# A change to a kernel

A Trainium2 kernel in raw Bass for eight cores. Each change is traced through the code before it is run; then its result is given, and at the end why.

## The inputs

From the reference program:

~~~python
kernel_name = 'mk_seq_postln_d1_jaxref_2048_fbcebd'
def setup_inputs(seed: int = 0):
    np.random.seed(seed)
    _w = jnp.asarray
    def _L0_attn_setup():
        import jax, jax.numpy as jnp
        import numpy as np
        D_MODEL = 2048
        N_HEADS = 16
        HEAD_DIM = D_MODEL // N_HEADS
        NEG_BIG = -1e+30
        key = jax.random.key(seed)
        ks = jax.random.split(key, 9)
        B, T = (2, 2048)
        s_in = 1.0 / np.sqrt(D_MODEL)
        s_hd = 1.0 / np.sqrt(D_MODEL)
        return {'q_input': jax.random.normal(ks[0], (B, T, D_MODEL), dtype=jnp.float32), 'Wq': jax.random.normal(ks[1], (D_MODEL, D_MODEL), dtype=jnp.float32) * s_in, 'bq': jnp.zeros((D_MODEL,), dtype=jnp.float32), 'Wk': jax.random.normal(ks[2], (HEAD_DIM, D_MODEL), dtype=jnp.float32) * s_in, 'bk': jnp.zeros((HEAD_DIM,), dtype=jnp.float32), 'Wv': jax.random.normal(ks[3], (HEAD_DIM, D_MODEL), dtype=jnp.float32) * s_in, 'bv': jnp.zeros((HEAD_DIM,), dtype=jnp.float32), 'Wo': jax.random.normal(ks[4], (D_MODEL, D_MODEL), dtype=jnp.float32) * s_hd, 'bo': jnp.zeros((D_MODEL,), dtype=jnp.float32)}
    _L0_attn_in = _L0_attn_setup()
    def _L0_ffn_setup():
        import jax, jax.numpy as jnp
        import numpy as np
        B, S, D, H = (4, 2048, 2048, 8192)
        def fwht(x):
            orig_shape = x.shape
            n = orig_shape[-1]
            x = x.reshape(-1, n)
            h = 1
            while h < n:
                xb = x.reshape(-1, n // (2 * h), 2, h)
                a = xb[:, :, 0, :]
                b = xb[:, :, 1, :]
                x = jnp.stack([a + b, a - b], axis=2).reshape(-1, n)
                h *= 2
            scale = jnp.asarray(1.0 / np.sqrt(n), dtype=x.dtype)
            return (x * scale).reshape(orig_shape)
        key = jax.random.key(seed)
        kx, k1, k2, k3 = jax.random.split(key, 4)
        x = jax.random.normal(kx, (B, S, D), dtype=jnp.float32)
        W1 = jax.random.normal(k1, (H, D), dtype=jnp.float32) * (1.0 / np.sqrt(D))
        W2 = jax.random.normal(k2, (D, H), dtype=jnp.float32) * (1.0 / np.sqrt(H))
        W3 = jax.random.normal(k3, (H, D), dtype=jnp.float32) * (1.0 / np.sqrt(D))
        return {'x': x, 'W1': W1, 'W2': W2, 'W3': W3}
    _L0_ffn_in = _L0_ffn_setup()
    _d = {
        "L0_attn_q_input": _L0_attn_in["q_input"],
        "L0_attn_Wq": _L0_attn_in["Wq"],
        "L0_attn_bq": _L0_attn_in["bq"],
        "L0_attn_Wk": _L0_attn_in["Wk"],
        "L0_attn_bk": _L0_attn_in["bk"],
        "L0_attn_Wv": _L0_attn_in["Wv"],
        "L0_attn_bv": _L0_attn_in["bv"],
        "L0_attn_Wo": _L0_attn_in["Wo"],
        "L0_attn_bo": _L0_attn_in["bo"],
        "L0_ffn_W1": _L0_ffn_in["W1"],
        "L0_ffn_W2": _L0_ffn_in["W2"],
        "L0_ffn_W3": _L0_ffn_in["W3"],
    }
    _x0 = _d["L0_attn_q_input"]
    _d["L0_attn_q_input"] = jax.random.normal(jax.random.fold_in(jax.random.key(seed), 1), (2, 4096, 2048), dtype=_x0.dtype)
    del _x0
    return _d
~~~

## The kernel

This version passes the check below. Parts that the changes do not touch are left out, as marked.

~~~python
import contextlib
import numpy as np
import ml_dtypes
import concourse.bass as bass
import concourse.mybir as mybir
from concourse.bass_utils import run_bass_kernel_spmd
F32 = mybir.dt.float32
BF16 = mybir.dt.bfloat16
U8 = mybir.dt.uint8
AF = mybir.ActivationFunctionType
AX = mybir.AxisListType
B, T, D, HN, HD, HF = 2, 4096, 2048, 16, 128, 8192
DC = D // 128
J = 8
NG = 4
SC = float(1.0 / np.sqrt(128.0))
FW = float(1.0 / np.sqrt(8192.0))
NEG = -1.0e30
EPS_LN = 1.0e-5
def build_program():
    nc = bass.Bass("TRN2", target_bir_lowering=False)
    XBT = nc.dram_tensor("XBT", [D, T], BF16, kind="ExternalInput")
    XTOWN = nc.dram_tensor("XTOWN", [128, DC * 1024], BF16, kind="ExternalInput")
    XOWN = nc.dram_tensor("XOWN", [1024, D], F32, kind="ExternalInput")
    WQS = nc.dram_tensor("WQS", [4, 128, 16 * 512], BF16, kind="ExternalInput")
    WKS = nc.dram_tensor("WKS", [128, DC * 128], BF16, kind="ExternalInput")
    WVS = nc.dram_tensor("WVS", [128, DC * 128], BF16, kind="ExternalInput")
    WOS = nc.dram_tensor("WOS", [4, 128, 16 * 512], BF16, kind="ExternalInput")
    W1S = nc.dram_tensor("W1S", [64, 128, DC * 128], BF16, kind="ExternalInput")
    W3S = nc.dram_tensor("W3S", [64, 128, DC * 128], BF16, kind="ExternalInput")
    W2T = nc.dram_tensor("W2T", [HF, D], BF16, kind="ExternalInput")
    BQC = nc.dram_tensor("BQC", [128, 16], F32, kind="ExternalInput")
    BKC = nc.dram_tensor("BKC", [128, 1], F32, kind="ExternalInput")
    BVC = nc.dram_tensor("BVC", [128, 1], F32, kind="ExternalInput")
    BOR = nc.dram_tensor("BOR", [1, D], F32, kind="ExternalInput")
    CONSTI = nc.dram_tensor("CONSTI", [128, 448], BF16, kind="ExternalInput")
    MASKI = nc.dram_tensor("MASKI", [128, 2048], F32, kind="ExternalInput")
    EPSI = nc.dram_tensor("EPSI", [128, 2], F32, kind="ExternalInput")
    OUT = nc.dram_tensor("OUT", [J, 128, D], F32, kind="ExternalOutput")
    W2P = nc.dram_tensor("W2P", [2, 64, 128, 1024], BF16)
    X1S = nc.dram_tensor("X1S", [J, 128, D], F32)
    stack = contextlib.ExitStack()
    with stack:
        ent = stack.enter_context
        def sem(name):
            return ent(nc.semaphore(name))
        GA = ent(nc.sbuf_tensor("GA", [128, 196608], U8))
        CB = ent(nc.sbuf_tensor("CB", [128, 448], BF16))
        BQ = ent(nc.sbuf_tensor("BQ", [128, 16], F32))
        BK = ent(nc.sbuf_tensor("BK", [128, 1], F32))
        BV = ent(nc.sbuf_tensor("BV", [128, 1], F32))
        BO2 = ent(nc.sbuf_tensor("BO2", [1, 2 * D], BF16))
        RR = ent(nc.sbuf_tensor("RR", [1, 1024], F32))
        RB2 = ent(nc.sbuf_tensor("RB2", [1, 1024], BF16))
        LNS = ent(nc.sbuf_tensor("LNS", [128, 64], F32))
        EPSB = ent(nc.sbuf_tensor("EPSB", [128, 2], F32))
        pb = [ent(nc.psum_tensor("pb%d" % i, [128, 512], F32)) for i in range(8)]
        dCB = sem("dCB")
        dMask = sem("dMask")
        dBQ = sem("dBQ")
        dEPS = sem("dEPS")
        dBK = sem("dBK")
        dBV = sem("dBV")
# ... lines 64 to 80 left out
        tK = sem("tK")
        tV = sem("tV")
        tVT = sem("tVT")
        tP0 = sem("tP0")
        tQ = sem("tQ")
        tQK = sem("tQK")
        tRS = sem("tRS")
        tRB = sem("tRB")
        tO = sem("tO")
        tXT = sem("tXT")
        tG = sem("tG")
        tL = sem("tL")
        tH = sem("tH")
        tDtau = sem("tDtau")
        tDend = sem("tDend")
        vBOd = sem("vBOd")
        vBOc = sem("vBOc")
        vP0 = sem("vP0")
        vMask = sem("vMask")
        vPair = sem("vPair")
        vRS = sem("vRS")
        vRec = sem("vRec")
        vAT = sem("vAT")
        vO = sem("vO")
        vBN = sem("vBN")
        vAggr = sem("vAggr")
        vMR = sem("vMR")
        vNB = sem("vNB")
        vXC = sem("vXC")
# ... lines 110 to 115 left out
        sQ = sem("sQ")
        sE = sem("sE")
        sLn = sem("sLn")
        sRs = sem("sRs")
# ... lines 120 to 123 left out
        sHid = sem("sHid")
        block = ent(nc.Block())
        GB = GA.bitcast(BF16)
        GF = GA.bitcast(F32)
        def vb(off, n):
            return GB[:, off // 2: off // 2 + n]
        def vf(off, n):
            return GF[:, off // 4: off // 4 + n]
        O_R = 0
        O_XTB = 0
        O_WQ = 0
        O_HID = 0
        O_KT = 65536
        O_VP = 73728
        O_MASK = 81920
        O_PB = 90112
        O_RECB = 98304
        O_VT = 102400
        O_P0 = 104448
        O_S1 = 104448
        O_KSQ = 120832
        O_B = 131072
        O_C = 163840
        R = vf(O_R, J * D)
        kT = vb(O_KT, 4096)
        vP = vb(O_VP, 4096)
        maskP = vf(O_MASK, 2048)
        pbuf = [vb(O_PB + i * 1024, 512) for i in range(8)]
        recB = [vf(O_RECB + i * 2048, 512) for i in range(2)]
        vTs = [vb(O_VT + i * 1024, 512) for i in range(2)]
        qT = vb(O_B, DC * 1024)
        woB = [vb(O_B + i * 16384, 8192) for i in range(2)]
        x1T = vb(O_B, DC * 1024)
        S1g = vf(O_B, 4 * D)
        xTown = vb(O_C, DC * 1024)
        attnT = vb(O_C, DC * 1024)
        hid = vb(O_HID, 64 * 1024)
        S1 = [vf(O_S1 + i * 8192, 2048) for i in range(2)]
        p0_wi = [vb(O_P0 + k * 4096, 2048) for k in range(2)]
        p0_st = [vb(O_P0 + 8192 + k * 4096, 2048) for k in range(2)]
        wkB = vb(O_B, 2048)
        wvB = vb(O_B + 4096, 2048)
        xtb = [vb(O_XTB + i * 16384, 8192) for i in range(2)]
        wqb = [vb(O_WQ + i * 16384, 8192) for i in range(2)]
        x1tm = [vb(O_KSQ + i * 4096, 2048) for i in range(2)]
        w1b = [vb(O_C + i * 4096, 2048) for i in range(2)]
        w3b = [vb(O_C + 8192 + i * 4096, 2048) for i in range(2)]
        silu = [vf(O_C + 16384 + i * 4096, 1024) for i in range(2)]
        hbuf = [vb(O_C + 24576 + i * 2048, 1024) for i in range(2)]
        NW2 = 4
        w2pb = [vb(O_C + i * 2048, 1024) for i in range(NW2)]
        x1rl = [vf(O_C + 8192 + i * 4096, 1024) for i in range(2)]
        outst = [vf(O_C + 16384 + i * 8192, 2048) for i in range(2)]
        IDN = CB[:, 0:128]
        H128 = CB[:, 128:256]
        H64 = CB[0:64, 256:320]
        H64B = CB[64:128, 256:320]
        ONEC = CB[:, 320:321]
        ONER = CB[0:1, 320:448]
        NU = J * NG
        NP0 = 64
        P0U = 16
        def n_exp(k, g):
            return NG * 4 * (k * (k + 1) // 2) + g * 4 * (k + 1)
        N_EXP = n_exp(J, 0)
        E_SW = n_exp(P0U // NG, P0U % NG)
        def score_bank(n):
            return (0, 1)[n % 2] if n < E_SW else (0, 1, 6, 7)[(n - E_SW) % 4]
        def tensor(e):
            def mm(out, lhsT, rhs, start, stop, tp=None):
                if tp is None:
                    return e.matmul(out, lhsT, rhs, start=start, stop=stop,
                                    skip_group_check=True)
                return e.matmul(out, lhsT, rhs, start=start, stop=stop,
                                skip_group_check=True, tile_position=tp)
            def p0_step(j):
                if j >= NP0:
                    return
                wi = p0_wi[j % 2]
                e.wait_ge(dP0in[j % 2], 32 * (j // 2 + 1))
                for q4 in range(4):
                    ps = pb[6 + q4 % 2]
                    if q4 < 2:
                        if j > 0:
                            e.wait_ge(vP0 if j % 2 == 0 else sP0, 4 * ((j - 1) // 2) + q4 + 3)
                    else:
                        e.wait_ge(sP0 if j % 2 == 0 else vP0, 4 * (j // 2) + q4 - 1)
                    mm(ps[0:64, :], H64, wi[0:64, q4 * 512:q4 * 512 + 512], True, True, tp=(0, 0))
                    mm(ps[64:128, :], H64B, wi[64:128, q4 * 512:q4 * 512 + 512], True, True,
                       tp=(64, 64)).then_inc(tP0, 1)
            j0 = 0
            e.wait_ge(dCB, 16)
            e.wait_ge(dWK, 16)
            e.wait_ge(dWV, 16)
            for blk in range(8):
# ... lines 219 to 232 left out
                for st in range(4):
                    sig = blk * 4 + st
                    if sig >= 2:
                        e.wait_ge(sVT, sig - 1)
                    mm(pb[4 + st % 2][:, 0:128], vTs[sl][:, st * 128:st * 128 + 128], IDN,
                       True, True).then_inc(tVT, 1)
                p0_step(j0)
                p0_step(j0 + 1)
# ... lines 241 to 244 left out
            for oq in range(4):
                sl = oq % 2
                e.wait_ge(dWQ[sl], 16 * (oq // 2 + 1))
                for ot in range(4):
# ... lines 249 to 252 left out
                    for c in range(DC):
                        for th in range(2):
                            m = mm(pb[bset + th][:],
                                   wqb[sl][:, c * 512 + ot * 128:c * 512 + ot * 128 + 128],
                                   xTown[:, c * 1024 + th * 512:c * 1024 + th * 512 + 512],
                                   c == 0, c == DC - 1)
                    m.then_inc(tQ, 1)
                    p0_step(j0)
                    j0 += 1
            qT3 = qT.rearrange("p (h x) -> p h x", x=1024)
            e.wait_ge(sVT, 32)
            e.wait_ge(sQ, 32)
            n = 0
            pair = 0
            def rb(u):
                e.wait_ge(vRS, 4 * u + 2)
                if u > 0:
                    e.wait_ge(vRec, u)
                mm(pb[5][:], ONER, RB2[0:1, 0:512], True, False)
                e.wait_ge(vRS, 4 * u + 4)
                mm(pb[5][:], ONER, RB2[0:1, 512:1024], False, True).then_inc(tRB, 1)
            for k in range(J):
                for g in range(NG):
                    u = k * NG + g
                    ntile = 4 * (k + 1)
                    n0 = n_exp(k, g)
                    def av(it):
                        nn = n0 + it
                        if it == 0 and u >= 2:
                            e.wait_ge(vAT, u - 1)
                        e.wait_ge(sE, nn + 1)
                        mm(pb[2 + g % 2][:], vP[:, it * 128:it * 128 + 128], pbuf[nn % 6],
                           it == 0, it == ntile - 1)
                        if it % 2 == 1:
                            p = nn // 2
                            e.wait_ge(vPair, p + 1)
                            if it == 1 and u > 0:
                                e.wait_ge(vRS, 4 * (u - 1) + 1)
                            mm(pb[4][0:1, :], ONEC, pbuf[6 + p % 2], it == 1,
                               it == ntile - 1).then_inc(tRS, 1)
                    for it in range(ntile):
                        nn = n0 + it
                        if nn < E_SW:
                            if nn >= 2:
                                e.wait_ge(sE, nn - 1)
                        elif nn - E_SW in (2, 3):
                            e.wait_ge(vP0, 4 * NP0 // 2)
                        elif nn - E_SW < 2:
                            e.wait_ge(sE, nn - 1)
                        else:
                            e.wait_ge(sE, nn - 3)
                        mm(pb[score_bank(nn)][:], kT[:, it * 128:it * 128 + 128],
                           qT3[:, 4 * g:4 * g + 4, k * 128:k * 128 + 128],
                           True, True).then_inc(tQK, 1)
                        if it == 2 and u > 0:
                            rb(u - 1)
                        if it >= 2:
                            av(it - 2)
                    av(ntile - 2)
                    av(ntile - 1)
                    p0_step(j0)
                    p0_step(j0 + 1)
                    j0 += 2
            rb(NU - 1)
            e.wait_ge(vAT, NU)
            e.wait_ge(vBOc, 4)
            for oc in range(4):
                sl = oc % 2
                e.wait_ge(dWO[sl], 16 * (oc // 2 + 1))
                for k in range(J):
                    c = oc * J + k
                    po = pb[k % 6]
                    if k >= 6:
                        e.wait_ge(vO, c - 5)
                    elif oc > 0:
                        e.wait_ge(vO, (oc - 1) * J + (k + 6 if k < 2 else k) + 1)
                    for h in range(HN):
                        mm(po[:], attnT[:, h * 1024 + k * 128:h * 1024 + k * 128 + 128],
                           woB[sl][:, h * 512:h * 512 + 512], h == 0, False)
                    mm(po[:], ONER, BO2[0:1, oc * 512:oc * 512 + 512], False, False)
                    mm(po[:], ONER, BO2[0:1, 2048 + oc * 512:2048 + oc * 512 + 512],
                       False, True).then_inc(tO, 1)
            for k in range(J):
                for c4 in range(4):
# ... lines 337 to 350 left out
                    m.then_inc(tXT, 1)
            def h128(tau):
                sl = tau % 2
                for th in range(2):
                    e.wait_ge(vHM, 2 * tau + th + 1)
                    mm(pb[4 * sl + th][:], H128, hbuf[sl][:, th * 512:th * 512 + 512],
                       True, True).then_inc(tH, 1)
            e.wait_ge(sXT, 4 * J)
            for tau in range(64):
# ... lines 360 to 385 left out
            for tg in range(2):
                for dh in range(2):
                    ps_ = 2 * tg + dh
                    for tau in range(64):
                        t = ps_ * 64 + tau
                        e.wait_ge(dW2[t % NW2], 16 * (t // NW2 + 1))
                        for tt in range(4):
# ... lines 393 to 400 left out
                            if tau == 63:
                                m.then_inc(tDend, 1)
                            elif tt == 3:
                                m.then_inc(tDtau, 1)
        def vector(e):
            def p0_step(j):
                if j >= NP0 or j % 2 == 0:
                    return
                for q4 in range(4):
                    e.wait_ge(tP0, 4 * j + q4 + 1)
                    if q4 == 0 and j >= 2:
                        e.wait_ge(dP0out[1], 32 * (j // 2))
                    e.tensor_copy(p0_st[1][:, q4 * 512:q4 * 512 + 512],
                                  pb[6 + q4 % 2][:]).then_inc(vP0, 1)
            e.wait_ge(dBOh, 16)
            for cc in range(4):
                sl = slice(cc * 512, cc * 512 + 512)
                e.wait_ge(dBOr, 16 * (cc + 1))
                if cc > 0:
                    e.wait_ge(vBOc, cc)
                e.tensor_sub(RR[0:1, 512:1024], RR[0:1, 0:512], BO2[0:1, sl]).then_inc(vBOd, 1)
                e.wait_ge(vBOd, cc + 1)
                e.tensor_copy(BO2[0:1, 2048 + cc * 512:2048 + cc * 512 + 512],
                              RR[0:1, 512:1024]).then_inc(vBOc, 1)
            j0 = 0
            for _ in range(16 + 16):
                p0_step(j0)
                j0 += 1
            attn4 = attnT.rearrange("p (h x) -> p h x", x=1024)
            def fin(u):
                k, g = u // NG, u % NG
                e.wait_ge(tRB, u + 1)
                if u >= 2:
                    e.wait_ge(vAT, u - 1)
                e.reciprocal(recB[u % 2], pb[5][:]).then_inc(vRec, 1)
                e.wait_ge(vRec, u + 1)
                if u == 0:
                    e.wait_ge(tQ, 16)
                e.tensor_mul(attn4[:, 4 * g:4 * g + 4, k * 128:k * 128 + 128],
                             pb[2 + g % 2][:], recB[u % 2]).then_inc(vAT, 1)
            e.wait_ge(dMask, 16)
            e.wait_ge(vBOc, 4)
            for k in range(J):
                for g in range(NG):
                    u = k * NG + g
                    ntile = 4 * (k + 1)
                    n0 = n_exp(k, g)
                    def pair_of(it):
                        p = (n0 + it) // 2
                        e.wait_ge(sE, n0 + it + 1)
                        if p >= 2:
                            e.wait_ge(tRS, p - 1)
                        e.tensor_add(pbuf[6 + p % 2], pbuf[(n0 + it - 1) % 6],
                                     pbuf[(n0 + it) % 6]).then_inc(vPair, 1)
                    for it in range(ntile):
                        if it >= 4 * k:
                            q4 = it - 4 * k
                            e.wait_ge(tQK, n0 + it + 1)
                            b = score_bank(n0 + it)
                            e.tensor_add(pb[b][:], pb[b][:],
                                         maskP[:, q4 * 512:q4 * 512 + 512]).then_inc(vMask, 1)
                        if it == 2 and u > 0:
                            fin(u - 1)
                        if it >= 2 and (it - 2) % 2 == 1:
                            pair_of(it - 2)
                    pair_of(ntile - 1)
                    e.wait_ge(tRS, n_exp(k, g) // 2 + ntile // 2)
                    e.tensor_scalar_add(RR[0:1, 0:512], pb[4][0:1, :], 1e-30).then_inc(vRS, 1)
                    e.wait_ge(vRS, 4 * u + 1)
                    if u > 0:
                        e.wait_ge(tRB, u)
                    e.tensor_copy(RB2[0:1, 0:512], RR[0:1, 0:512]).then_inc(vRS, 1)
                    e.wait_ge(vRS, 4 * u + 2)
                    e.tensor_sub(RR[0:1, 512:1024], RR[0:1, 0:512], RB2[0:1, 0:512]).then_inc(vRS, 1)
                    e.wait_ge(vRS, 4 * u + 3)
                    e.tensor_copy(RB2[0:1, 512:1024], RR[0:1, 512:1024]).then_inc(vRS, 1)
                    p0_step(j0)
                    p0_step(j0 + 1)
                    j0 += 2
            fin(NU - 1)
            e.wait_ge(dR, 16)
            for oc in range(4):
                for k in range(J):
                    e.wait_ge(tO, oc * J + k + 1)
                    e.tensor_add(R[:, k * 2048 + oc * 512:k * 2048 + oc * 512 + 512],
                                 pb[k % 6][:],
                                 R[:, k * 2048 + oc * 512:k * 2048 + oc * 512 + 512]).then_inc(vO, 1)
            def stats(x, i):
                st = LNS[:, (i % 2) * 32:(i % 2) * 32 + 32]
                for cc in range(4):
                    e.bn_stats(st[:, cc * 6:cc * 6 + 6],
                               x[:, cc * 512:cc * 512 + 512]).then_inc(vBN, 1)
                e.wait_ge(vBN, 4 * i + 4)
                e.bn_aggr(st[:, 24:26], st[:, 0:24]).then_inc(vAggr, 1)
                e.wait_ge(sRs, i + 1)
                e.tensor_mul(st[:, 28:29], st[:, 24:25], st[:, 27:28]).then_inc(vMR, 1)
                e.wait_ge(vMR, i + 1)
                e.tensor_scalar_mul(st[:, 29:30], st[:, 28:29], -1.0).then_inc(vNB, 1)
# ... lines 499 to 534 left out
        def scalar(e):
            def p0_step(j):
                if j >= NP0 or j % 2 == 1:
                    return
                for q4 in range(4):
                    e.wait_ge(tP0, 4 * j + q4 + 1)
                    if q4 == 0 and j >= 2:
                        e.wait_ge(dP0out[0], 32 * (j // 2))
                    e.copy(p0_st[0][:, q4 * 512:q4 * 512 + 512],
                           pb[6 + q4 % 2][:]).then_inc(sP0, 1)
            j0 = 0
            e.wait_ge(dBK, 16)
            e.wait_ge(dBV, 16)
            for blk in range(8):
                sl = blk % 2
                e.wait_ge(tK, blk + 1)
                e.activation(kT[:, blk * 512:blk * 512 + 512], pb[sl][:], AF.Identity,
                             bias=BK[:]).then_inc(sK, 1)
                e.wait_ge(tV, blk + 1)
                if blk >= 2:
                    e.wait_ge(tVT, 4 * (blk - 1))
                e.activation(vTs[sl], pb[2 + sl][:], AF.Identity, bias=BV[:]).then_inc(sV, 1)
                for st in range(4):
                    sig = blk * 4 + st
                    e.wait_ge(tVT, sig + 1)
                    e.copy(vP[:, sig * 128:sig * 128 + 128],
                           pb[4 + st % 2][:, 0:128]).then_inc(sVT, 1)
                p0_step(j0)
                p0_step(j0 + 1)
                j0 += 2
            e.wait_ge(dBQ, 16)
            for h in range(HN):
                bset = 0 if h % 2 == 0 else 2
                e.wait_ge(tQ, h + 1)
                for th in range(2):
                    e.activation(qT[:, h * 1024 + th * 512:h * 1024 + th * 512 + 512],
                                 pb[bset + th][:], AF.Identity, bias=BQ[:, h:h + 1]).then_inc(sQ, 1)
                p0_step(j0)
                j0 += 1
            nmask = 0
            for k in range(J):
                for g in range(NG):
                    ntile = 4 * (k + 1)
                    n0 = n_exp(k, g)
                    for it in range(ntile):
                        nn = n0 + it
                        if it >= 4 * k:
                            nmask += 1
                            e.wait_ge(vMask, nmask)
                        else:
                            e.wait_ge(tQK, nn + 1)
                        if nn >= 6:
                            e.wait_ge(tRS, nn // 2 - 2)
                        e.activation(pbuf[nn % 6], pb[score_bank(nn)][:], AF.Exp,
                                     scale=SC).then_inc(sE, 1)
                    p0_step(j0)
                    p0_step(j0 + 1)
                    j0 += 2
            def rstd(i):
                st = LNS[:, (i % 2) * 32:(i % 2) * 32 + 32]
                e.wait_ge(vAggr, i + 1)
                e.activation(st[:, 26:27], st[:, 25:26], AF.Ln, bias=EPSB[:, 1:2]).then_inc(sLn, 1)
                e.wait_ge(sLn, i + 1)
                e.activation(st[:, 27:28], st[:, 26:27], AF.Exp, scale=-0.5).then_inc(sRs, 1)
                e.wait_ge(sRs, i + 1)
                e.wait_ge(vNB, i + 1)
                return st
            e.wait_ge(dEPS, 16)
            e.wait_ge(tO, 4 * J)
            e.wait_ge(dP0out[0], 32 * 32)
            e.wait_ge(dP0out[1], 32 * 32)
            for k in range(J):
# ... lines 607 to 614 left out
                if k >= 2:
                    e.wait_ge(tXT, 4 * (k - 1))
                e.copy(x1tm[k % 2][:, 0:1024], S1[k % 2][:, 0:1024]).then_inc(sXC, 1)
                for c4 in range(4):
                    e.wait_ge(tXT, 4 * k + c4 + 1)
                    dst = x1T.rearrange("p (c x) -> p c x", x=1024)[
                        :, c4 * 4:c4 * 4 + 4, k * 128:k * 128 + 128]
                    e.copy(dst, pb[4 + c4 % 2][:].rearrange("p (c x) -> p c x", x=128)).then_inc(sXT, 1)
            def hid_out(tau):
                sl = tau % 2
                for th in range(2):
                    e.wait_ge(tH, 2 * tau + th + 1)
                    e.activation(hid[:, tau * 1024 + th * 512:tau * 1024 + th * 512 + 512],
                                 pb[4 * sl + th][:], AF.Identity, scale=FW).then_inc(sHid, 1)
# ... lines 629 to 641 left out
            for tg in range(2):
                for tt in range(4):
# ... lines 644 to 648 left out
                    e.activation(outst[m % 2], S1g[:, tt * 2048:tt * 2048 + 2048], AF.Identity,
                                 bias=st[:, 29:30], scale=st[:, 27:28]).then_inc(sNM, 1)
        def gpsimd(e):
            srcs = W2T.rearrange("(a i) d -> i a d", i=128)
            def p0_step(j):
                if j >= NP0:
                    return
                wi = p0_wi[j % 2]
                if j >= 2:
                    e.wait_ge(tP0, 4 * (j - 1))
                e.dma_start(wi[0:64, :], srcs[2 * j]).then_inc(dP0in[j % 2], 16)
                e.dma_start(wi[64:128, :], srcs[2 * j + 1]).then_inc(dP0in[j % 2], 16)
# ... lines 661 to 684 left out
            for u in range(NU):
                p0_step(j0)
                p0_step(j0 + 1)
                j0 += 2
            e.wait_ge(vAT, NU)
            for oc in range(4):
                sl = oc % 2
# ... lines 692 to 719 left out
            for i in range(2):
                e.wait_ge(dOUT[i], 64)
        def sync(e):
            dsts = W2P.rearrange("a t i d -> i t a d", i=128)
            def p0_step(j):
                if j >= NP0:
                    return
                stb = p0_st[j % 2]
                sA = stb[0:64, :].rearrange("p (a d) -> p a d", a=2)
                sB = stb[64:128, :].rearrange("p (a d) -> p a d", a=2)
                e.wait_ge(sP0 if j % 2 == 0 else vP0, 4 * (j // 2) + 4)
                e.dma_start(dsts[2 * j], sA).then_inc(dP0out[j % 2], 16)
                e.dma_start(dsts[2 * j + 1], sB).then_inc(dP0out[j % 2], 16)
            e.dma_start(CB[:], CONSTI[:]).then_inc(dCB, 16)
            e.dma_start(maskP, MASKI[:]).then_inc(dMask, 16)
            e.dma_start(BQ[:], BQC[:]).then_inc(dBQ, 16)
            e.dma_start(EPSB[:], EPSI[:]).then_inc(dEPS, 16)
            e.dma_start(BK[:], BKC[:]).then_inc(dBK, 16)
            e.dma_start(BV[:], BVC[:]).then_inc(dBV, 16)
            for cc in range(4):
                if cc > 0:
                    e.wait_ge(vBOd, cc)
                e.dma_start(RR[0:1, 0:512], BOR[0:1, cc * 512:cc * 512 + 512]).then_inc(dBOr, 16)
            for j in range(32):
                p0_step(j)
# ... lines 745 to 773 left out
def _host_inputs(inputs):
# ... lines 775 to 787 left out
    C = np.ascontiguousarray
    bfc = ml_dtypes.bfloat16
    WQS = C(Wq.reshape(4, 512, 16, 128).transpose(0, 3, 2, 1)).reshape(4, 128, 16 * 512).astype(bfc)
    WOS = C(Wo.reshape(4, 512, 16, 128).transpose(0, 3, 2, 1)).reshape(4, 128, 16 * 512).astype(bfc)
    WKS = C(Wk.reshape(128, 16, 128).transpose(2, 1, 0)).reshape(128, 16 * 128).astype(bfc)
    WVS = C(Wv.reshape(128, 16, 128).transpose(2, 1, 0)).reshape(128, 16 * 128).astype(bfc)
    W1S = C(W1.reshape(64, 128, 16, 128).transpose(0, 3, 2, 1)).reshape(64, 128, 2048).astype(bfc)
    W3S = C(W3.reshape(64, 128, 16, 128).transpose(0, 3, 2, 1)).reshape(64, 128, 2048).astype(bfc)
    W2Tc = C(W2.T).astype(bfc)
    BQCa = C(bq.reshape(16, 128).T)
    BKCa = C(bk.reshape(128, 1))
    BVCa = C(bv.reshape(128, 1))
    BORa = C(bo.reshape(1, D))
    bf = ml_dtypes.bfloat16
    CONST = np.zeros((128, 448), dtype=bf)
    CONST[:, 0:128] = np.eye(128, dtype=bf)
    def hadamard(n):
        M = np.array([[1.0]], dtype=np.float32)
        while M.shape[0] < n:
            M = np.block([[M, M], [M, -M]])
        return M
    CONST[:, 128:256] = hadamard(128).astype(bf)
    CONST[0:64, 256:320] = hadamard(64).astype(bf)
    CONST[64:128, 256:320] = hadamard(64).astype(bf)
    CONST[:, 320:448] = np.ones((128, 128), dtype=bf)
    EPSIv = np.zeros((128, 2), dtype=f32)
    EPSIv[:, 0] = 1e-30
    EPSIv[:, 1] = EPS_LN
    in_maps = []
    for core in range(8):
        b, r = core // 4, core % 4
        xb = x[b]
        xbT = C(xb.T).astype(bfc)
        xown = C(xb.reshape(32, 128, D)[r::4].reshape(1024, D))
        xTown = C(xown.reshape(8, 128, 16, 128).transpose(3, 2, 0, 1)).reshape(128, 16 * 1024).astype(bfc)
        sp = np.arange(128)[:, None]
        tp = np.arange(128)[None, :]
        maskP = np.zeros((128, 2048), dtype=f32)
        for q in range(4):
            m = np.where(q * 128 + sp >= r * 128 + tp, NEG, 0.0).astype(f32)
            maskP[:, q * 512:(q + 1) * 512] = np.tile(m, (1, 4))
        in_maps.append({
            "XBT": xbT, "XTOWN": xTown, "XOWN": xown,
            "WQS": WQS, "WKS": WKS, "WVS": WVS, "WOS": WOS,
            "W1S": W1S, "W3S": W3S, "W2T": W2Tc,
            "BQC": BQCa, "BKC": BKCa, "BVC": BVCa, "BOR": BORa,
            "CONSTI": CONST, "MASKI": maskP,
            "EPSI": EPSIv,
        })
    return in_maps
def kernel(**inputs):
    in_maps = _host_inputs(inputs)
    nc = build_program()
    res = run_bass_kernel_spmd(nc, in_maps, core_ids=list(range(8)))
    out = np.empty((B, T, D), dtype=np.float32)
    for core in range(8):
        b, r = core // 4, core % 4
        o = np.asarray(res.results[core]["OUT"])
        for j in range(J):
            t0 = (4 * j + r) * 128
            out[b, t0:t0 + 128, :] = o[j]
    return out
~~~

## The check

Each version is built for the chip and then run in the instruction-level simulator with its race detector on. The run must end, and the outputs must be finite and agree with the reference within bounds. A version can fail by a data race, a semaphore race, a deadlock, NaN or inf, wrong values, a read of memory that it has not written, or a refusal by the build. The simulator fills memory that was never written with NaN and refuses most reads of bytes that still belong to an earlier tile. The race detector takes semaphore waits and drains, with what follows from them, as order. Queue order serves between TensorE's matmuls and transposes, except in the row-tile case below; on another engine it does not order a compute instruction's write after an earlier compute instruction's read, whatever the distance. It also counts as data races, when nothing orders them, two engines on one PSUM bank and 32-partition quadrant, reads included; two matmuls from different row tiles of one tiling mode into one bank and quadrant; and two Pool instructions in which different Q7 cores both read or both write the same 16 partitions, the cores being counted from each operand's start partition. A wait on an engine's compute instruction covers its earlier compute instructions. Most reads of SBUF or PSUM bytes last written under another tensor's name are refused, padding included.

## Change 1, to the kernel above

~~~diff
--- before.py
+++ after.py
@@ -34,7 +34,7 @@
     BVC = nc.dram_tensor("BVC", [128, 1], F32, kind="ExternalInput")
     BOR = nc.dram_tensor("BOR", [1, D], F32, kind="ExternalInput")
     CONSTI = nc.dram_tensor("CONSTI", [128, 448], BF16, kind="ExternalInput")
-    MASKI = nc.dram_tensor("MASKI", [128, 2048], F32, kind="ExternalInput")
+    MASKI = nc.dram_tensor("MASKI", [128, 128], F32, kind="ExternalInput")
     EPSI = nc.dram_tensor("EPSI", [128, 2], F32, kind="ExternalInput")
     OUT = nc.dram_tensor("OUT", [J, 128, D], F32, kind="ExternalOutput")
     W2P = nc.dram_tensor("W2P", [2, 64, 128, 1024], BF16)
@@ -51,10 +51,11 @@
         BV = ent(nc.sbuf_tensor("BV", [128, 1], F32))
         BO2 = ent(nc.sbuf_tensor("BO2", [1, 2 * D], BF16))
         RR = ent(nc.sbuf_tensor("RR", [1, 1024], F32))
-        RB2 = ent(nc.sbuf_tensor("RB2", [1, 1024], BF16))
+        RS = ent(nc.sbuf_tensor("RS", [128, 16], F32))
         LNS = ent(nc.sbuf_tensor("LNS", [128, 64], F32))
         EPSB = ent(nc.sbuf_tensor("EPSB", [128, 2], F32))
-        pb = [ent(nc.psum_tensor("pb%d" % i, [128, 512], F32)) for i in range(8)]
+        PS = ent(nc.psum_tensor("PS", [128, 4096], F32))
+        pb = [PS[:, i * 512:i * 512 + 512] for i in range(8)]
         dCB = sem("dCB")
         dMask = sem("dMask")
         dBQ = sem("dBQ")
@@ -84,8 +85,8 @@
         tP0 = sem("tP0")
         tQ = sem("tQ")
         tQK = sem("tQK")
-        tRS = sem("tRS")
-        tRB = sem("tRB")
+        tAV = sem("tAV")
+        tAT = sem("tAT")
         tO = sem("tO")
         tXT = sem("tXT")
         tG = sem("tG")
@@ -97,9 +98,10 @@
         vBOc = sem("vBOc")
         vP0 = sem("vP0")
         vMask = sem("vMask")
-        vPair = sem("vPair")
-        vRS = sem("vRS")
+        vInit = sem("vInit")
+        vSum = sem("vSum")
         vRec = sem("vRec")
+        vAN = sem("vAN")
         vAT = sem("vAT")
         vO = sem("vO")
         vBN = sem("vBN")
@@ -135,9 +137,10 @@
         O_HID = 0
         O_KT = 65536
         O_VP = 73728
-        O_MASK = 81920
-        O_PB = 90112
-        O_RECB = 98304
+        O_MASK = 82432
+        O_PB = 82944
+        O_PD = 89088
+        O_AN = 97280
         O_VT = 102400
         O_P0 = 104448
         O_S1 = 104448
@@ -146,10 +149,13 @@
         O_C = 163840
         R = vf(O_R, J * D)
         kT = vb(O_KT, 4096)
-        vP = vb(O_VP, 4096)
-        maskP = vf(O_MASK, 2048)
-        pbuf = [vb(O_PB + i * 1024, 512) for i in range(8)]
-        recB = [vf(O_RECB + i * 2048, 512) for i in range(2)]
+        VW = 136
+        vP = vb(O_VP, 32 * VW)
+        vP3 = vP.rearrange("p (s x) -> p s x", x=VW)
+        maskP = vf(O_MASK, 128)
+        pbuf = [vb(O_PB + i * 1024, 512) for i in range(6)]
+        pdiag = [vb(O_PD + i * 1024, 512) for i in range(8)]
+        attn = [vb(O_AN + i * 1024, 512) for i in range(2)]
         vTs = [vb(O_VT + i * 1024, 512) for i in range(2)]
         qT = vb(O_B, DC * 1024)
         woB = [vb(O_B + i * 16384, 8192) for i in range(2)]
@@ -178,17 +184,27 @@
         H128 = CB[:, 128:256]
         H64 = CB[0:64, 256:320]
         H64B = CB[64:128, 256:320]
-        ONEC = CB[:, 320:321]
         ONER = CB[0:1, 320:448]
         NU = J * NG
         NP0 = 64
         P0U = 16
         def n_exp(k, g):
             return NG * 4 * (k * (k + 1) // 2) + g * 4 * (k + 1)
-        N_EXP = n_exp(J, 0)
+        def n_full(k, g):
+            return n_exp(k, g) - 4 * (k * NG + g)
         E_SW = n_exp(P0U // NG, P0U % NG)
         def score_bank(n):
             return (0, 1)[n % 2] if n < E_SW else (0, 1, 6, 7)[(n - E_SW) % 4]
+        def p_tile(k, g, it):
+            if it < 4 * k:
+                return pbuf[(n_full(k, g) + it) % 6]
+            return pdiag[((k * NG + g) % 2) * 4 + it - 4 * k]
+        def cols(k, it):
+            return slice(max(0, it - 4 * k) * 32, 128)
+        def av_bank(u):
+            return 2 + 2 * (u % 2)
+        def heads(t):
+            return t.rearrange("p (h x) -> p h x", h=4)
         def tensor(e):
             def mm(out, lhsT, rhs, start, stop, tp=None):
                 if tp is None:
@@ -262,34 +278,28 @@
             qT3 = qT.rearrange("p (h x) -> p h x", x=1024)
             e.wait_ge(sVT, 32)
             e.wait_ge(sQ, 32)
-            n = 0
-            pair = 0
-            def rb(u):
-                e.wait_ge(vRS, 4 * u + 2)
-                if u > 0:
-                    e.wait_ge(vRec, u)
-                mm(pb[5][:], ONER, RB2[0:1, 0:512], True, False)
-                e.wait_ge(vRS, 4 * u + 4)
-                mm(pb[5][:], ONER, RB2[0:1, 512:1024], False, True).then_inc(tRB, 1)
+            e.wait_ge(vInit, 2)
+            def turn(u):
+                e.wait_ge(vAN, u + 1)
+                for j in range(4):
+                    m = mm(pb[av_bank(u)][:, j * 128:j * 128 + 128],
+                           attn[u % 2][:, j * 128:j * 128 + 128], IDN, True, True)
+                m.then_inc(tAT, 1)
             for k in range(J):
                 for g in range(NG):
                     u = k * NG + g
                     ntile = 4 * (k + 1)
                     n0 = n_exp(k, g)
                     def av(it):
-                        nn = n0 + it
                         if it == 0 and u >= 2:
                             e.wait_ge(vAT, u - 1)
-                        e.wait_ge(sE, nn + 1)
-                        mm(pb[2 + g % 2][:], vP[:, it * 128:it * 128 + 128], pbuf[nn % 6],
-                           it == 0, it == ntile - 1)
-                        if it % 2 == 1:
-                            p = nn // 2
-                            e.wait_ge(vPair, p + 1)
-                            if it == 1 and u > 0:
-                                e.wait_ge(vRS, 4 * (u - 1) + 1)
-                            mm(pb[4][0:1, :], ONEC, pbuf[6 + p % 2], it == 1,
-                               it == ntile - 1).then_inc(tRS, 1)
+                        e.wait_ge(sE, n0 + it + 1)
+                        for j in range(4):
+                            o = av_bank(u) * 512 + j * 256
+                            m = mm(PS[:, o:o + 129],
+                                   p_tile(k, g, it)[:, j * 128:j * 128 + 128],
+                                   vP3[:, it, 0:129], it == 0 and j % 2 == 0, it == ntile - 1)
+                        m.then_inc(tAV, 1)
                     for it in range(ntile):
                         nn = n0 + it
                         if nn < E_SW:
@@ -301,19 +311,20 @@
                             e.wait_ge(sE, nn - 1)
                         else:
                             e.wait_ge(sE, nn - 3)
-                        mm(pb[score_bank(nn)][:], kT[:, it * 128:it * 128 + 128],
-                           qT3[:, 4 * g:4 * g + 4, k * 128:k * 128 + 128],
+                        cs = cols(k, it)
+                        mm(heads(pb[score_bank(nn)])[:, :, cs], kT[:, it * 128:it * 128 + 128],
+                           qT3[:, 4 * g:4 * g + 4, k * 128 + cs.start:k * 128 + 128],
                            True, True).then_inc(tQK, 1)
-                        if it == 2 and u > 0:
-                            rb(u - 1)
                         if it >= 2:
                             av(it - 2)
+                        if it == 3 and u > 0:
+                            turn(u - 1)
                     av(ntile - 2)
                     av(ntile - 1)
                     p0_step(j0)
                     p0_step(j0 + 1)
                     j0 += 2
-            rb(NU - 1)
+            turn(NU - 1)
             e.wait_ge(vAT, NU)
             e.wait_ge(vBOc, 4)
             for oc in range(4):
@@ -427,57 +438,59 @@
                 p0_step(j0)
                 j0 += 1
             attn4 = attnT.rearrange("p (h x) -> p h x", x=1024)
-            def fin(u):
+            def divide(u):
+                ps = PS[:, av_bank(u) * 512:av_bank(u) * 512 + 1024].rearrange("p (h x) -> p h x", h=4)
+                rs = RS[:, (u % 2) * 8:(u % 2) * 8 + 4]
+                rec = RS[:, (u % 2) * 8 + 4:(u % 2) * 8 + 8]
+                e.wait_ge(tAV, n_exp(*divmod(u + 1, NG)))
+                e.tensor_scalar_add(rs, ps[:, :, 128], 1e-30).then_inc(vSum, 1)
+                e.wait_ge(vSum, u + 1)
+                e.reciprocal(rec, rs).then_inc(vRec, 1)
+                e.wait_ge(vRec, u + 1)
+                if u >= 2:
+                    e.wait_ge(tAT, u - 1)
+                e.tensor_mul(heads(attn[u % 2]), ps[:, :, 0:128],
+                             rec.unsqueeze(2).to_broadcast([128, 4, 128])).then_inc(vAN, 1)
+            def turned(u):
                 k, g = u // NG, u % NG
-                e.wait_ge(tRB, u + 1)
-                if u >= 2:
-                    e.wait_ge(vAT, u - 1)
-                e.reciprocal(recB[u % 2], pb[5][:]).then_inc(vRec, 1)
-                e.wait_ge(vRec, u + 1)
                 if u == 0:
                     e.wait_ge(tQ, 16)
-                e.tensor_mul(attn4[:, 4 * g:4 * g + 4, k * 128:k * 128 + 128],
-                             pb[2 + g % 2][:], recB[u % 2]).then_inc(vAT, 1)
+                e.wait_ge(tAT, u + 1)
+                e.tensor_copy(attn4[:, 4 * g:4 * g + 4, k * 128:k * 128 + 128],
+                              heads(pb[av_bank(u)])).then_inc(vAT, 1)
+            e.wait_ge(tVT, 32)
+            e.memset(vP3[:, :, 128:129], 1.0).then_inc(vInit, 1)
+            e.memset(vb(O_PD, 8 * 512), 0.0).then_inc(vInit, 1)
             e.wait_ge(dMask, 16)
-            e.wait_ge(vBOc, 4)
+            mask3 = maskP.rearrange("p (h x) -> p h x", h=4)
             for k in range(J):
                 for g in range(NG):
                     u = k * NG + g
-                    ntile = 4 * (k + 1)
                     n0 = n_exp(k, g)
-                    def pair_of(it):
-                        p = (n0 + it) // 2
-                        e.wait_ge(sE, n0 + it + 1)
-                        if p >= 2:
-                            e.wait_ge(tRS, p - 1)
-                        e.tensor_add(pbuf[6 + p % 2], pbuf[(n0 + it - 1) % 6],
-                                     pbuf[(n0 + it) % 6]).then_inc(vPair, 1)
-                    for it in range(ntile):
-                        if it >= 4 * k:
-                            q4 = it - 4 * k
-                            e.wait_ge(tQK, n0 + it + 1)
-                            b = score_bank(n0 + it)
-                            e.tensor_add(pb[b][:], pb[b][:],
-                                         maskP[:, q4 * 512:q4 * 512 + 512]).then_inc(vMask, 1)
-                        if it == 2 and u > 0:
-                            fin(u - 1)
-                        if it >= 2 and (it - 2) % 2 == 1:
-                            pair_of(it - 2)
-                    pair_of(ntile - 1)
-                    e.wait_ge(tRS, n_exp(k, g) // 2 + ntile // 2)
-                    e.tensor_scalar_add(RR[0:1, 0:512], pb[4][0:1, :], 1e-30).then_inc(vRS, 1)
-                    e.wait_ge(vRS, 4 * u + 1)
+                    def mask(q4):
+                        it = 4 * k + q4
+                        e.wait_ge(tQK, n0 + it + 1)
+                        b = heads(pb[score_bank(n0 + it)])[:, :, q4 * 32:q4 * 32 + 32]
+                        e.tensor_add(b, b, mask3).then_inc(vMask, 1)
+                    if k == 0:
+                        mask(0)
+                        mask(1)
                     if u > 0:
-                        e.wait_ge(tRB, u)
-                    e.tensor_copy(RB2[0:1, 0:512], RR[0:1, 0:512]).then_inc(vRS, 1)
-                    e.wait_ge(vRS, 4 * u + 2)
-                    e.tensor_sub(RR[0:1, 512:1024], RR[0:1, 0:512], RB2[0:1, 0:512]).then_inc(vRS, 1)
-                    e.wait_ge(vRS, 4 * u + 3)
-                    e.tensor_copy(RB2[0:1, 512:1024], RR[0:1, 512:1024]).then_inc(vRS, 1)
+                        divide(u - 1)
+                    if k == 0:
+                        mask(2)
+                        mask(3)
+                    if u > 0:
+                        turned(u - 1)
+                    if k > 0:
+                        for q4 in range(4):
+                            mask(q4)
                     p0_step(j0)
                     p0_step(j0 + 1)
                     j0 += 2
-            fin(NU - 1)
+            divide(NU - 1)
+            turned(NU - 1)
+            e.wait_ge(vBOc, 4)
             e.wait_ge(dR, 16)
             for oc in range(4):
                 for k in range(J):
@@ -557,7 +570,7 @@
                 for st in range(4):
                     sig = blk * 4 + st
                     e.wait_ge(tVT, sig + 1)
-                    e.copy(vP[:, sig * 128:sig * 128 + 128],
+                    e.copy(vP3[:, sig, 0:128],
                            pb[4 + st % 2][:, 0:128]).then_inc(sVT, 1)
                 p0_step(j0)
                 p0_step(j0 + 1)
@@ -571,7 +584,11 @@
                                  pb[bset + th][:], AF.Identity, bias=BQ[:, h:h + 1]).then_inc(sQ, 1)
                 p0_step(j0)
                 j0 += 1
+            full = [n_exp(k, g) + it for k in range(J) for g in range(NG) for it in range(4 * k)]
+            def full_at(f):
+                return full[f]
             nmask = 0
+            e.wait_ge(vInit, 2)
             for k in range(J):
                 for g in range(NG):
                     ntile = 4 * (k + 1)
@@ -583,9 +600,14 @@
                             e.wait_ge(vMask, nmask)
                         else:
                             e.wait_ge(tQK, nn + 1)
-                        if nn >= 6:
-                            e.wait_ge(tRS, nn // 2 - 2)
-                        e.activation(pbuf[nn % 6], pb[score_bank(nn)][:], AF.Exp,
+                        f = n_full(k, g) + it
+                        if it < 4 * k and f >= 6:
+                            e.wait_ge(tAV, full_at(f - 6) + 1)
+                        elif it >= 4 * k and g + k * NG >= 2:
+                            e.wait_ge(tAV, n_exp(*divmod(g + k * NG - 1, NG)))
+                        cs = cols(k, it)
+                        e.activation(heads(p_tile(k, g, it))[:, :, cs],
+                                     heads(pb[score_bank(nn)])[:, :, cs], AF.Exp,
                                      scale=SC).then_inc(sE, 1)
                     p0_step(j0)
                     p0_step(j0 + 1)
@@ -818,14 +840,11 @@
         b, r = core // 4, core % 4
         xb = x[b]
         xbT = C(xb.T).astype(bfc)
-        xown = C(xb.reshape(32, 128, D)[r::4].reshape(1024, D))
+        xown = C(xb.reshape(8, 4, 4, 32, D)[:, :, r].reshape(1024, D))
         xTown = C(xown.reshape(8, 128, 16, 128).transpose(3, 2, 0, 1)).reshape(128, 16 * 1024).astype(bfc)
         sp = np.arange(128)[:, None]
-        tp = np.arange(128)[None, :]
-        maskP = np.zeros((128, 2048), dtype=f32)
-        for q in range(4):
-            m = np.where(q * 128 + sp >= r * 128 + tp, NEG, 0.0).astype(f32)
-            maskP[:, q * 512:(q + 1) * 512] = np.tile(m, (1, 4))
+        tp = np.arange(32)[None, :]
+        maskP = np.tile(np.where(sp >= r * 32 + tp, NEG, 0.0).astype(f32), (1, 4))
         in_maps.append({
             "XBT": xbT, "XTOWN": xTown, "XOWN": xown,
             "WQS": WQS, "WKS": WKS, "WVS": WVS, "WOS": WOS,
@@ -843,7 +862,5 @@
     for core in range(8):
         b, r = core // 4, core % 4
         o = np.asarray(res.results[core]["OUT"])
-        for j in range(J):
-            t0 = (4 * j + r) * 128
-            out[b, t0:t0 + 128, :] = o[j]
+        out[b].reshape(8, 4, 4, 32, D)[:, :, r] = o.reshape(8, 4, 32, D)
     return out
~~~

### Trace

1. The diff, in order.
- MASKI becomes [128,128].
- RB2 goes and RS [128,16] F32 comes. PSUM becomes one tensor PS with `pb[i]` as slices.
- tRS, tRB, vPair and vRS go. tAV, tAT, vInit, vSum and vAN come.
- Offsets change for mask, pbuf, pdiag and attn. vP gets a pitch of 136.
- Helpers are added: `n_full`, `p_tile`, `cols`, `av_bank`, `heads`.
- TensorE: `rb` goes, `turn` comes, `av` swaps its operands and writes 129 columns, and scores are written on `cols` only.
- VectorE: `fin` and `pair_of` become `divide` and `turned`. Two memsets are added and the masks are narrower.
- ScalarE: vP copies use the new pitch, and exp has new slots and waits.
- Host: tokens are interleaved by 32, with a new mask and a new output scatter.

2. SBUF map. vP takes 32*136*2 = 8704 B, 73728 to 82432 = O_MASK. The mask takes 512 B, to 82944. pbuf takes 6*1024, to 89088. pdiag takes 8192, to 97280. attn takes 2048, to 99328, below O_VT 102400. No overlap. RS is 64 B against the 2048 B of RB2, so space shrinks.

3. Host indices. Core r owns tokens 512k+128a+32r+t, placed at column 32a+t of block k. Key tile 4k+q4 holds keys 512k+128*q4+sp. Sub-block a>q4 is wholly visible, a<q4 wholly hidden, and a=q4 is hidden where sp >= 32r+t. The new mask says exactly that, and `cols` starts at 32*q4. The output assignment uses the same reshape on contiguous `out[b]`, which is a view. Consistent.

4. Are hidden columns zero for AV? `e.memset(vb(O_PD, 8 * 512), 0.0)` clears all eight slots, and slot (u%2)*4+q4 always serves the same q4. At q4=3 exp writes only columns 96:128 per head, so 0:96 stays zero for every u. ScalarE and TensorE both wait vInit 2. Closed.

5. Who writes column 128 of vP3? The memset of 1.0 does, after tVT 32. By itself that wait does not cover ScalarE's last two copies, because tVT 32 implies only sVT 30. Do they collide? The copies cover elements 0:128 of each 136 and the memset covers element 128, so the bytes are disjoint. AV reads 0:129, so pad 129:136 is never read. TensorE waits both sVT 32 and vInit 2.

6. AV accumulation. u=0: o = 1024, 1280, 1536, 1792, that is bank 2 at 0 and 256, bank 3 at 0 and 256. The 129 columns stay within a bank. Start is true at it=0 for j=0 and j=2. j=1 shares the bank of j=0 with start false. Does it add onto stale data? The Trainium skill on PSUM says the first start clears the bits of the whole bank on the written quadrants, and a later group on disjoint columns then overwrites. The matmuls are issued j=0 then j=1, and j=1 never sets start, so j=0's sums survive. Every 129th column is the key sum. Correct.

7. Bank reuse. u=0 uses banks 2,3, read earlier by the Q activations and covered by sQ 32. u=1 uses 4,5, read by the vP copies and covered by sVT 32. u=2 waits vAT 1, the `turned(0)` copy, which follows both of `divide(0)`'s reads on VectorE. `turn(u)` overwrites bank av_bank(u) only after vAN u+1, the last read in divide. Last unit: `turn(31)` waits vAN 32, then vAT 32 precedes the output projection. No bank is shared by two engines without order.

8. Scores. Writes cover [128,4,w] with w=128,96,64,32 on the diagonal. Mask and exp read only inside those columns. Bank reuse waits are the same counts: nn=2 waits sE 1, E_SW=160 waits sE 159, 162 and 163 wait vP0 128, 164 waits sE 161. Diagonal exp waits vMask, so the sE wait also covers the mask's access.

9. Exp slots. Full tile f=6 waits tAV full_at(0)+1; the first full tile has nn=16, so tAV 17, which is exactly its AV. A middle one: u=5 has n_exp(1,1)=24, n_full=4. Its it=2 is f=6 and nn=26, a wait on AV 16, already issued when TensorE does `av` of unit 4. Diagonal u=2 waits tAV n_exp(0,1)=4, the end of unit 0, the last reader of that parity. At u=31 it waits n_exp(7,2), the end of unit 29. Correct.

10. Counts in divide. `n_exp(*divmod(u + 1, NG))`: u=0 gives 4, u=3 gives n_exp(1,0)=16, u=31 gives n_exp(8,0)=576. One tAV per tile is attached to j=3. Match.

11. VectorE hazards. rs to reciprocal waits vSum, and rec to multiply waits vRec. Is rs rewritten at u+2 over an unordered read? vRec u+1 was waited after that read. Is rec rewritten over the multiply's read? `turned(u)` waits tAT u+1, and `turn(u)` waited vAN u+1, so that read is ordered. attn[u%2] at u+2 waits tAT u+1, after TensorE's read. Closed.

12. Deadlock, k=0, u=1. VectorE: mask0, mask1, divide(0), mask2, mask3, turned(0). TensorE: scores 4,5,6, av(0), score 7, av(1), turn(0), av(2), av(3). Score 6 waits sE 5, needing mask0; score 7 waits sE 6, needing mask1; turn(0) waits divide(0), whose AV 4 ended earlier. masks 2 and 3 need scores 6 and 7, issued before turn. It advances. u=2: av(0) waits vAT 1, reached at the end of VectorE's unit 1.

13. Deadlock, k>0, u=4. VectorE does divide(3), turned(3), then masks. TensorE reaches turn(3) at it=3, needing only exps of tiles 0 and 1, which are full tiles with no mask. At u=31 it is the same. P0 steps sit after masks on VectorE and after exps on ScalarE, while TensorE issues them after the unit's AV. Both consumers reach them. No cycle.

14. Operands. The broadcast rec is an SBUF input beside one PSUM input. attn as the stationary operand is [128,128] bf16, giving attn.T in [dim, query] order, as attn4 wants. RR is now used only for the bias split, and vBOc 4 is still waited. attnT aliases xTown; the `tQ` 16 wait remains. A wholly masked query has sum 0+1e-30 and numerator 0, giving 0, finite.

15. Left-out gpsimd, scalar and sync lines are not touched; the printed woB load follows vAT 32, after all qT reads. Whether every new AP form builds rests on the builder.

16. No fault was found. The riskiest new access is the AV accumulation of two heads in one bank, closed by `it == 0 and j % 2 == 0`. The next is the wrap of turn and divide, closed by vAN, tAT and vAT. The forecast is a pass, with some remaining doubt on the new access patterns.

Verdict before the run: it passes the check (chance of passing: 84 in 100).

### Result

The version passed the check. It also gave the right result on a Trainium2 chip.

## Why change 1 passed

A near version read memory that it had not written, or went out of bounds:

~~~text
RuntimeError: Attempt to read data for sbuf tensor GA (id: 6) accessed memory that's partially uninitialized
~~~

From that version to this one:

~~~diff
--- before.py
+++ after.py
@@ -571,5 +571,5 @@
                     sig = blk * 4 + st
                     e.wait_ge(tVT, sig + 1)
-                    e.copy(vP[:, sig * 128:sig * 128 + 128],
+                    e.copy(vP3[:, sig, 0:128],
                            pb[4 + st % 2][:, 0:128]).then_inc(sVT, 1)
                 p0_step(j0)
~~~

The change widens each V tile in `vP` from 128 to `VW = 136` elements, so that `vP3[:, it, 0:129]` holds 128 values and a column of ones. Writer and reader must share that pitch. `e.copy(vP3[:, sig, 0:128], ...)` fills elements 136*sig to 136*sig+127, and `e.memset(vP3[:, :, 128:129], 1.0)` fills the next one. Together they cover exactly what AV reads; pad elements 129 to 135 are never read.

The near version copied to `sig * 128`, so its last copy ended at element 4095. Tile 30 is read from 4080 to 4208. Elements 4096 to 4207 had no writer, since the mask now starts only at byte 82432. That fits the refused, "partially uninitialized" read of `GA`. It is likely the AV matmul at `it = 30`, which only k=7 reaches; the message names no instruction. Earlier tiles would already read V values shifted by 8 elements per tile. The deciding rule, no read of unwritten bytes, comes from the check and the message; the addresses come from the code.

The trace in hindsight. The forecast was right. Step 5 decided it: copies on 0:128 of each 136, the memset on 128, reads on 0:129. Its sVT 30 count is right, and both waits before AV are there. Recounted and holding: the map ending at 99328, E_SW = 160, the tAV counts 4, 16, 17 and 576, the score waits 159, 161 and 128, and the `turn` order in steps 12 and 13. Step 15 rests on left-out lines: it speaks of "the printed woB load", of which only `e.wait_ge(vAT, NU)` and the loop head are printed. The result settles its doubt about whether the new access patterns build, and the chip run also supports the two-heads-per-bank accumulation of step 6.

To carry over. When a packed buffer gets a wider row pitch, compute the element range of every writer and reader under that pitch. Check the last rows first, where a writer left at the old pitch falls short of what is read.
